# A change to a kernel

A Trainium2 kernel in raw Bass. Each change is traced through the code before it is run; then its result is given, and at the end why.

## The inputs

From the reference program:

~~~python
kernel_name = 'mk_prb_d2_jaxref_r8_1ff470'
~~~

The reference program's inputs, by name, type and shape:

~~~text
L0_attn_x: float32 [32, 256, 128]
L0_attn_Wq: float32 [128, 128]
L0_attn_bq: float32 [128]
L0_attn_Wk: float32 [128, 128]
L0_attn_bk: float32 [128]
L0_attn_Wv: float32 [128, 128]
L0_attn_bv: float32 [128]
L0_attn_Wo: float32 [128, 128]
L0_attn_bo: float32 [128]
L0_attn_g: float32 [16]
L0_attn_Wg1: float32 [64, 128]
L0_attn_bg1: float32 [64]
L0_attn_Wg2: float32 [16, 64]
L0_attn_bg2: float32 [16]
L0_ffn_Wr1: float32 [128, 32]
L0_ffn_br1: float32 [32]
L0_ffn_Wr2: float32 [32, 8]
L0_ffn_br2: float32 [8]
L0_ffn_Ws1: float32 [128, 512]
L0_ffn_bs1: float32 [512]
L0_ffn_Ws2: float32 [512, 128]
L0_ffn_bs2: float32 [128]
L0_ffn_We1: float32 [8, 128, 512]
L0_ffn_be1: float32 [8, 512]
L0_ffn_We2: float32 [8, 512, 128]
L0_ffn_be2: float32 [8, 128]
L1_attn_A_re: float32 [128, 64]
L1_attn_A_im: float32 [128, 64]
L1_attn_log_dt: float32 [128]
L1_attn_C_re: float32 [128, 64]
L1_attn_C_im: float32 [128, 64]
L1_attn_D: float32 [128]
L1_attn_W_out: float32 [128, 256]
L1_attn_b_out: float32 [256]
L1_attn_gamma: float32 [128]
L1_attn_beta: float32 [128]
L1_ffn_attn_nw: float32 [128]
L1_ffn_attn_nb: float32 [128]
L1_ffn_wg: float32 [128, 8]
L1_ffn_inter_w: float32 [8, 128, 512]
L1_ffn_inter_b: float32 [8, 512]
L1_ffn_output_w: float32 [8, 512, 128]
L1_ffn_output_b: float32 [8, 128]
L1_ffn_res_inter_w: float32 [128, 512]
L1_ffn_res_inter_b: float32 [512]
L1_ffn_res_output_w: float32 [512, 128]
L1_ffn_res_output_b: float32 [128]
L1_ffn_res_coef: float32 [128, 2]
~~~

## The kernel

This version passes the check below. Parts that the changes do not touch are left out, as marked.

~~~python
from contextlib import ExitStack, contextmanager
import numpy as np
import concourse.bass as bass
from concourse import mybir
F32 = mybir.dt.float32
F16 = mybir.dt.float16
ALU = mybir.AluOpType
ACT = mybir.ActivationFunctionType
AX = mybir.AxisListType
P = 128
B, T, D = 32, 256, 128
TOKENS = B * T
TILES = TOKENS // P
H, DK = 16, 8
HG = 64
E = 8
EA = E + 1
INTER = 512
KI = INTER // P
# ... lines 20 to 22 left out
GROUP = 4
GROUPS = TILES // GROUP
GN = GROUP * P
# ... lines 26 to 28 left out
LOW = 16
# ... lines 30 to 33 left out
LOT = 256
LOTS = (2 * TOKENS // LOT + E, TOKENS // LOT)
UNROLL = 4
# ... lines 37 to 39 left out
P_DOWN = INTER
P_BIAS = P_DOWN + KI * D
P_OUT = P_BIAS + KI
PACK = P_OUT + D
# ... lines 44 to 59 left out
    def __init__(self, engine, sem, first=0):
        self.engine, self.sem, self.first, self.n = engine, sem, first, 0
# ... lines 62 to 94 left out
def build(nc, a, out):
    with ExitStack() as ctx:
        def sb(name, shape, dt=F32):
            return ctx.enter_context(nc.sbuf_tensor(name, shape, dt))
        ps = ctx.enter_context(nc.psum_tensor("ps", [P, 8, 512], F32))
# ... lines 100 to 130 left out
        m["packs"] = sb("packs", [P, E, PACK])
# ... lines 132 to 135 left out
        with ExitStack() as layer:
            m["toeplitz"] = layer.enter_context(nc.sbuf_tensor("toeplitz", [P, LEAD, CH, T], F32))
            shared0_and_gate1(nc, a, m)
            middle(nc, a, m, out)
def first(nc, a, m, out):
    ps, cst, stream, xT, ident = m["ps"], m["cst"], m["stream"], m["xT"], m["ident"]
# ... lines 142 to 149 left out
    PRODUCT_BANK = (7, 5, 6, 7)
    LOADS = 8
    COUNTS = (1, 2)
    with ExitStack() as ctx:
# ... lines 154 to 172 left out
        hidden = sb("hidden", [HG + R1 + 1, 2, GN])
# ... lines 174 to 186 left out
        before = spare[:, n:2 * n].rearrange("p (e t) -> p e t", e=E)
# ... lines 188 to 191 left out
        sem, block = ctx.enter_context(stage(nc, "k_",
            ("s4_loaded", "cst_loaded", "rows_loaded", "w_loaded", "dt", "args", "expo", "sine", "pair", "pick",
                "dcol", "turned_pair", "copied", "product", "product_out", "zeroed", "cleaned", "blank", "chain",
                "ones", "power", "moments", "rstd", "xn_ready", "turned", "xT_ready", "hidden_ready", "relu_ready",
                "gelu_done", "logits", "routed", "weighed", "gate", "gated", "mask", "counts") + tuple(f"x{i}" for i in range(LOADS))))
# ... lines 197 to 201 left out
        def store_kernel(sp):
            sp.wait_ge(sem["product_out"], ROUNDS)
            for h in range(8):
                own = slice(LOW * h, LOW * h + LOW)
                sp.dma_start(m["kernel_dram"][h::8, 0:T].rearrange("g (i j) -> i g j", j=LOW),
                                 product[own, :, own]).then_inc(m["kernel_stored"], 16)
        @block.sync
        def _(sp):
            sp.dma_start(s4[:, :], a["s4"]).then_inc(sem["s4_loaded"], 16)
            for i in range(LOADS):
                some = slice(i * per_load, (i + 1) * per_load)
# ... lines 213 to 226 left out
        def _(pool):
# ... lines 228 to 236 left out
            pool.memset(hidden[HG + R1:HG + R1 + 1, :, :], 1.0).then_inc(sem["ones"], 1)
# ... lines 238 to 248 left out
        def _(act):
# ... lines 250 to 276 left out
            def take_xT(g):
                act.wait_ge(sem["turned"], g + 1)
                act.copy(xT[:, columns(g)], ps[:, g % 2, :]).then_inc(sem["xT_ready"], 1)
            def activate(g):
                u = g % 2
                act.wait_ge(sem["hidden_ready"], g + 1)
# ... lines 283 to 300 left out
            act.wait_ge(sem["routed"], 1)
# ... lines 302 to 304 left out
            act.wait_ge(sem["routed"], 2)
# ... lines 306 to 309 left out
        def _(dve):
            c = Chain(dve, sem["chain"])
            tt, ts, stt = dve.tensor_tensor, dve.tensor_scalar, dve.scalar_tensor_tensor
# ... lines 313 to 317 left out
            dve.tensor_copy(dcol[:, :, LOW - 1], skip.broadcast_to([P, 8])).then_inc(sem["dcol"], 1)
# ... lines 319 to 322 left out
            ts(decay[:, 1, :], are, dt1[:, :], float(LOW), ALU.mult, ALU.mult).then_inc(sem["args"], 1)
# ... lines 324 to 332 left out
            ts(phase[:, :, :], phase[:, :, :], edge, -edge, ALU.min, ALU.max).then_inc(sem["args"], 1)
# ... lines 334 to 379 left out
            def measure(g):
# ... lines 381 to 390 left out
                ts(rstd[:, u, :], mv[:, u, :, 1], EPS, None, ALU.add).then_inc(sem["moments"], 1)
# ... lines 392 to 398 left out
            def choose_first():
                c.link(dve.tensor_reduce(v[0][:, :], logits, AX.X, ALU.max))
                tt(z[:, :, :], logits, wide(v[0][:, :]), ALU.subtract).then_inc(sem["routed"], 1)
            def choose_two():
# ... lines 403 to 411 left out
                tt(v[2][:, :], v[1][:, :], v[0][:, :], ALU.subtract).then_inc(sem["routed"], 1)
# ... lines 413 to 435 left out
            def weigh_two():
                dve.wait_ge(sem["weighed"], 2)
                c.link(ts(v[3][:, :], v[2][:, :], 1.0, None, ALU.add))
# ... lines 439 to 442 left out
            wide = lambda t: t.unsqueeze(2).broadcast_to([P, TILES, E])
# ... lines 444 to 459 left out
            c.did(ts(m["gate"][:, :], m["gate"][:, :], gs[:, :], None, ALU.mult))
# ... lines 461 to 463 left out
        def _(pe):
# ... lines 465 to 474 left out
            def multiply(r):
# ... lines 476 to 478 left out
                for k in range(4):
                    g = 4 * r + k
                    bank = ps[:, PRODUCT_BANK[r], P * k:P * k + P]
                    lo, hi = (pairT[:, part, 8 * g:8 * g + 8, :].rearrange("p h i -> p (h i)") for part in range(2))
                    pe.matmul(bank, hi, lo, start=True, stop=False)
                    ins = pe.matmul(bank, pick[:, g, :, :].rearrange("p h i -> p (h i)"),
                                    dcol[:, :, :].rearrange("p h j -> p (h j)"), start=False, stop=True)
                ins.then_inc(sem["product"], 1)
            def turn(g):
# ... lines 488 to 492 left out
                ins.then_inc(sem["turned"], 1)
            def make_hidden(g):
# ... lines 495 to 498 left out
                pe.matmul(ps[0:HG + R1, 2 + u, :], w[:, :], xT[:, columns(g)], start=True, stop=True)\
                  .then_inc(sem["hidden_ready"], 1)
            def make_logits(g):
                u = g % 2
                pe.wait_ge(sem["relu_ready"], g + 1)
                for k in range(GROUP):
                    n = E * (g * GROUP + k)
                    ins = pe.matmul(ps[:, 4, n:n + E], hidden[HG:HG + R1 + 1, u, P * k:P * k + P],
# ... lines 507 to 529 left out
def first_of(c, dve, mask, value, best, tmp, jrev):
    wide = lambda t: t.unsqueeze(2).broadcast_to([P, TILES, E])
# ... lines 532 to 536 left out
def softmax_parts(c, dve, act_done, args_ready, logits, top, z, total):
    wide = lambda t: t.unsqueeze(2).broadcast_to(list(z.shape))
# ... lines 539 to 544 left out
def attention(nc, a, m):
    ps, stream, xT, ident, ident16 = m["ps"], m["stream"], m["xT"], m["ident"], m["ident16"]
    QUADS = H // 4
    OUT0, IN, PV, OUT1 = 4, 5, 6, 7
    with ExitStack() as ctx:
# ... lines 550 to 565 left out
        sem, block = ctx.enter_context(stage(nc, "a_",
            ("loaded", "v_zero", "v_ready", "qk_projected", "qk_ready", "v_projected", "v_taken", "squared", "summed",
                "seeds", "seeded", "newton", "rooted", "normal", "highs", "stacked", "q_turned", "k_turned", "q_taken", "k_taken", "scores",
                "probs", "pv", "oT_ready", "out_turned", "rsum", "on_ready", "on_turned", "onT_ready", "mixed", "added",
                "scattered")))
# ... lines 571 to 575 left out
        def _(sp):
            sp.dma_start(wqkv[:, :], a["wqkv"]).then_inc(sem["loaded"], 16)
            sp.dma_start(wo[:, :], a["wo"]).then_inc(sem["loaded"], 16)
            sp.dma_start(m["packs"][:, :, :], a["experts0"][:, 0:E, :]).then_inc(m["packs_loaded"], 16)
            sp.dma_start(m["pack0"][:, :], a["experts0"][:, E, :]).then_inc(m["pack0_loaded"], 16)
        @block.tensor
        def _(pe):
            def project_qk(b):
                if has(b - 3):
                    pe.wait_ge(sem["v_taken"], b - 2)
                elif b:
# ... lines 587 to 599 left out
            def turn_stack(which):
                bank = ps[:, IN, :].bitcast(F16)
                for g in range(4):
                    for t in range(2):
                        ins = pe.transpose(bank[:, g * T + t * P:g * T + t * P + P],
# ... lines 605 to 646 left out
            def turn_out(b):
                pe.wait_ge(sem["oT_ready"], 2 * b + 2)
                if b:
                    pe.wait_ge(sem["added"], b)
# ... lines 651 to 699 left out
            pe.wait_ge(sem["loaded"], 32)
# ... lines 701 to 725 left out
        def _(pool):
# ... lines 727 to 736 left out
            def scatter(b, n):
                pool.wait_ge(sem["probs"], b * PAIRS + 2 * n + 1)
                scatter_tile(pool, m, 0, 2 * b + n // 2, n % 2).then_inc(sem["scattered"], 16)
# ... lines 740 to 751 left out
            pool.wait_ge(sem["scattered"], 16 * 2 * TILES)
        @block.vector
        def _(dve):
# ... lines 755 to 761 left out
            def take_qk(b):
                dve.wait_ge(sem["qk_projected"], b + 1)
                wide = rows[:, R_BQKV:R_BQKV + 2 * D].unsqueeze(1).broadcast_to([P, 2, 2 * D])
                dve.tensor_tensor(qk[:, b % 2, :, :], ps[:, IN, :].rearrange("p (t n) -> p t n", t=2), wide, ALU.add)\
                   .then_inc(sem["qk_ready"], 1)
            def take_v(b):
# ... lines 768 to 770 left out
                wide = rows[:, R_BQKV + 2 * D:R_BQKV + 3 * D].rearrange("p (h d) -> p h d", d=DK)\
                    .unsqueeze(1).broadcast_to([P, 2, H, DK])
# ... lines 773 to 775 left out
            def squares(b):
# ... lines 777 to 779 left out
                dve.tensor_reduce(rn[:, b % 2, :], sq[:, :, :].rearrange("p t (h d) -> p (t h) d", d=DK),
                                  AX.X, ALU.add).then_inc(sem["summed"], 1)
            def seed(b):
                dve.wait_ge(sem["summed"], b + 1)
                first_guess(Chain(dve, sem["seeds"], b * SEED_STEPS), rn[:, b % 2, :], guess[:, :], root[:, b % 2, :])
                dve.engine_nop().then_inc(sem["seeded"], 1)
            def unit(b):
                dve.wait_ge(sem["rooted"], b + 1)
                dve.tensor_tensor(sq[:, :, :].rearrange("p t (h d) -> p (t h) d", d=DK),
                                  qk[:, b % 2, :, :].rearrange("p t (h d) -> p (t h) d", d=DK),
                                  root[:, b % 2, :].unsqueeze(2).broadcast_to([P, 4 * H, DK]),
                                  ALU.mult).then_inc(sem["normal"], 1)
            def halves():
                for which in range(2):
                    high = (slice(0, 4, 2), slice(0, 4, 3))[which]
                    low = (slice(1, 4, 2), slice(1, 3))[which]
                    for t in range(2):
                        wide = sq[:, t, D * which:D * which + D].rearrange("p (h d) -> p h d", d=DK)\
                            .unsqueeze(2).broadcast_to([P, H, 2, DK])
                        yield stack[which][:, t * H:t * H + H, :, :], high, low, wide
            def cut_high(b):
                dve.wait_ge(sem["normal"], b + 1)
# ... lines 802 to 806 left out
            def cut_low(b):
                dve.wait_ge(sem["highs"], b + 1)
                for s, high, low, wide in halves():
                    ins = dve.tensor_tensor(s[:, :, low, :], wide, s[:, :, 0:1, :].broadcast_to([P, H, 2, DK]),
# ... lines 811 to 817 left out
            def normalise(b):
                dve.wait_ge(sem["out_turned"], b + 1)
                o = [ps[:, bank, :].rearrange("p (h e) -> p h e", e=VW) for bank in (OUT0, OUT1)]
# ... lines 821 to 824 left out
                for t in range(2):
                    ins = dve.tensor_tensor(on[:, t, :].rearrange("p (h d) -> p h d", d=DK), o[t][:, :, 0:DK],
                                            rsum[:, t, :].unsqueeze(2).broadcast_to([P, H, DK]), ALU.mult)
# ... lines 828 to 832 left out
            def add(b):
                dve.wait_ge(sem["mixed"], b + 1)
                s = stream[:, 2 * b:2 * b + 2, :]
                dve.tensor_tensor(s, s, ps[:, OUT1, 0:T].rearrange("p (t d) -> p t d", d=D), ALU.add)\
                   .then_inc(sem["added"], 1)
# ... lines 838 to 872 left out
    pe.matmul(m["ps"][:, banks[1], :], ones[:, :], flat, start=True, stop=True).then_inc(sem["counts"], 1)
# ... lines 874 to 876 left out
        ins = dve.tensor_tensor_scan(before[:, e, :], ones[:, 0:TILES], totals[:, e, :], 0.0, ALU.mult, ALU.add)
# ... lines 878 to 886 left out
def grouped(nc, a, m, layer):
    ps, ident = m["ps"], m["ident"]
# ... lines 889 to 891 left out
    with ExitStack() as ctx:
        def sb(name, shape, dt=F32):
            return ctx.enter_context(nc.sbuf_tensor(f"{name}_{layer}", shape, dt))
        packs = m["packs"]
        own = sb("own", [P, UNROLL, PACK])
# ... lines 897 to 899 left out
        hidden = sb("slot_h", [P, 2, KI, LOT])
# ... lines 901 to 904 left out
        sem, block = ctx.enter_context(stage(nc, f"r{layer}_",
            ["loaded", "own_ready", "turned", "x_ready", "upped", "hidden_ready", "downed",
                "first_ready", "picked", "weight_ready", "biased", "y_ready", "y_seen", "y_free",
# ... lines 908 to 911 left out
        def _(sp):
            sp.dma_start(nwb[:, :], a["nwb"]).then_inc(sem["loaded"], 16)
            with sp.Fori(0, lots // UNROLL) as i:
                for j in range(UNROLL):
                    sp.wait_ge(sem["downed"], i * UNROLL + j + 1)
# ... lines 917 to 923 left out
        def _(dve):
            def get_own(t, j):
                dve.wait_ge(sem["downed"], t + 1)
                e = dve.value_load(m["table_int"][0:1, bass.ds(t, 1)], min_val=0, max_val=E - 1)
                dve.tensor_copy(own[:, j, :], packs[:, bass.ds(e, 1), :].rearrange("p e n -> p (e n)"))\
# ... lines 929 to 941 left out
            def take_x(t, j):
                dve.wait_ge(sem["turned"], t + 1)
# ... lines 944 to 949 left out
                ins.then_inc(sem["x_ready"], 1)
            def put_y(t, j):
                dve.wait_ge(sem["weight_ready"], t + UNROLL + 1)
                dve.wait_ge(sem["downed"], t + UNROLL + 1)
                dve.tensor_tensor(y[:, j, :, :], ps[:, 6 + j % 2, 0:HALVES * D].rearrange("p (h d) -> p h d", d=D),
                                  own[:, j, P_OUT:PACK].unsqueeze(1).broadcast_to([P, HALVES, D]),
# ... lines 956 to 959 left out
                ins.then_inc(sem["y_ready"], 1)
            dve.sem_inc(sem["x_ready"], 2)
            dve.sem_inc(sem["y_ready"], 2)
            dve.sem_inc(sem["weight_ready"], UNROLL)
            dve.wait_ge(sem["loaded"], 16)
# ... lines 965 to 967 left out
        def _(pool):
            pool.sem_inc(sem["y_free"], UNROLL)
            def send(t, j):
                pool.wait_ge(sem["y_ready"], t + 3)
# ... lines 972 to 982 left out
        def _(pe):
            pe.sem_inc(sem["downed"], UNROLL)
            pe.sem_inc(sem["upped"], 4)
            def turn(t, j):
                pe.wait_ge(sem[f"rows{j}"], rows_loaded(t, j))
                pe.wait_ge(sem["x_ready"], t + 1)
                for h in range(HALVES):
                    ins = pe.transpose(ps[:, 4 + j % 2, P * h:P * h + P], rows[:, j, h, 0:D], ident)
                ins.then_inc(sem["turned"], 1)
            def make_hidden(t, j):
                pe.wait_ge(sem["x_ready"], t + 3)
                pe.wait_ge(sem["own_ready"], t + 1)
                pe.wait_ge(sem["hidden_ready"], t + 1)
                for k in range(KI):
                    ins = pe.matmul(ps[:, 2 * (j % 2) + k // 2, (k % 2) * LOT:(k % 2) * LOT + LOT],
                                    own[:, j, P * k:P * k + P], xs[:, j % 2, :], start=True, stop=True)
                    if k % 2 == 1:
                        ins.then_inc(sem["upped"], 1)
            def make_out(t, j):
                pe.wait_ge(sem["hidden_ready"], t + 3)
                pe.wait_ge(sem["y_ready"], t + 1)
                for h in range(HALVES):
                    for k in range(KI):
                        n = INTER + D * k
                        ins = pe.matmul(ps[:, 6 + j % 2, P * h:P * h + P], hidden[:, j % 2, k, P * h:P * h + P],
                                        own[:, j, n:n + D], start=(k == 0), stop=(k == KI - 1))
                ins.then_inc(sem["downed"], 1)
            staggered(pe, [(turn, 0), (make_hidden, 1), (make_out, 2)], lots, UNROLL)
            pe.wait_ge(m["pack0_loaded"], 16)
            for g in range(2):
                for k in range(KI):
# ... lines 1014 to 1018 left out
        def _(act):
            act.sem_inc(sem["hidden_ready"], 2)
            def activate(t, j):
                act.wait_ge(sem["downed"], t + UNROLL - 1)
                for k in range(KI):
                    if k % 2 == 0:
                        act.wait_ge(sem["upped"], t * 2 + (k // 2 + 5))
                    ins = act.activation(hidden[:, j % 2, k, :],
                                         ps[:, 2 * (j % 2) + k // 2, (k % 2) * LOT:(k % 2) * LOT + LOT],
                                         act_func, bias=own[:, j, P_BIAS + k:P_BIAS + k + 1])
                ins.then_inc(sem["hidden_ready"], 1)
            staggered(act, [(activate, 0)], lots, UNROLL)
            act.wait_ge(m["pack0_loaded"], 16)
            for g in range(2):
                for k in range(KI):
                    act.wait_ge(sem["lead_upped"], g * KI + k + 1)
                    act.activation(m["h"][:, g, k, :], ps[:, k, :], ACT.Silu,
                                   bias=m["pack0"][:, P_BIAS + k:P_BIAS + k + 1]).then_inc(sem["lead_hidden"], 1)
def shared0_and_gate1(nc, a, m):
    ps, stream, xT, ident, z = m["ps"], m["stream"], m["xT"], m["ident"], m["xn"]
    pack = m["pack0"]
    BUFFERS = 2
    EARLY = 12
    with ExitStack() as ctx:
# ... lines 1043 to 1045 left out
        hidden = m["h"]
        result = sb("result", [P, GROUP, D])
        routed = sb("routed", [P, BUFFERS, 2, GROUP, D])
# ... lines 1049 to 1053 left out
        sem, block = ctx.enter_context(stage(nc, "e0_",
            ("loaded", "upped", "hidden_ready", "downed", "bias_ready", "summed", "chain", "consumed",
                "raised", "roots", "xn_ready", "z_ready", "turned", "aT_ready", "logits", "kept")
            + tuple(f"routed{u}" for u in range(BUFFERS))))
# ... lines 1058 to 1061 left out
        def _(sp):
            sp.dma_start(wg[:, :], a["wg"]).then_inc(sem["loaded"], 16)
            sp.dma_start(nwb[:, :], a["nwb"]).then_inc(sem["loaded"], 16)
            for g in range(GROUPS):
                if g >= BUFFERS:
                    sp.wait_ge(sem["consumed"], g - BUFFERS + 1)
                for c in range(2):
                    sp.dma_start(routed[:, g % BUFFERS, c, :, :], y[c][:, tiles(g), :])\
                      .then_inc(sem[f"routed{g % BUFFERS}"], 16)
# ... lines 1071 to 1073 left out
        def _(pool):
            def shift(g):
                pool.wait_ge(sem["kept"], g + 1)
                some = stream[:, tiles(g), :]
                pool.tensor_tensor(some, some, m["rows"][:, R_BETA:R_BETA + D].unsqueeze(1)
                                   .broadcast_to([P, GROUP, D]), ALU.add)
# ... lines 1080 to 1090 left out
        def _(pe):
            def make_hidden(g, ks):
                for k in ks:
                    if g:
                        pe.wait_ge(sem["hidden_ready"], (g - 1) * KI + k + 1)
                    pe.matmul(ps[:, k, :], pack[:, P * k:P * k + P], xT[:, columns(g)],
                              start=True, stop=True).then_inc(sem["upped"], 1)
            def make_out(g):
                pe.wait_ge(sem["hidden_ready"], (g + 1) * KI)
                if g:
                    pe.wait_ge(sem["summed"], g)
                for t in range(GROUP):
                    for k in range(KI):
                        n = P_DOWN + D * k
                        ins = pe.matmul(ps[:, 4, P * t:P * t + P], hidden[:, g % 2, k, P * t:P * t + P],
                                        pack[:, n:n + D], start=(k == 0), stop=(k == KI - 1))
                ins.then_inc(sem["downed"], 1)
            def turn(g):
# ... lines 1109 to 1112 left out
                    ins = pe.transpose(ps[:, 6, P * k:P * k + P], z[:, g * GROUP + k, :], ident)
                ins.then_inc(sem["turned"], 1)
            def make_logits(g):
                pe.wait_ge(sem["aT_ready"], g + 1)
                bank, g0 = (7, 0) if g < EARLY else (5, EARLY)
                for k in range(GROUP):
                    n = (E + 2) * ((g - g0) * GROUP + k)
                    first = g * GN + P * k
# ... lines 1121 to 1127 stand in the diff
                if g >= 2:
# ... lines 1129 to 1134 stand in the diff
                    make_out(g)
        @block.scalar
        def _(act):
            def activate(g, ks):
                if g >= 2 and 0 in ks:
                    act.wait_ge(sem["downed"], g - 1)
                for k in ks:
                    act.wait_ge(sem["upped"], g * KI + k + 1)
                    act.activation(hidden[:, g % 2, k, :], ps[:, k, :], ACT.Silu,
                                   bias=pack[:, P_BIAS + k:P_BIAS + k + 1]).then_inc(sem["hidden_ready"], 1)
            def normalise_again(g):
                act.wait_ge(sem["xn_ready"], g + 1)
                u = g % 2
                for k in range(GROUP):
                    ins = act.activation(z[:, g * GROUP + k, :], xn[:, u, k, :], ACT.Identity,
                                         bias=m["zero"][:, 0:1], scale=roots[:, u, 1, k:k + 1])
                ins.then_inc(sem["z_ready"], 1)
            def take_aT(g):
                act.wait_ge(sem["turned"], g + 1)
# ... lines 1154 to 1163 stand in the diff
                    activate(g + 1, range(2, KI))
                if 1 <= g <= GROUPS:
                    normalise_again(g - 1)
        @block.vector
        def _(dve):
            c = Chain(dve, sem["chain"])
            tt, ts = dve.tensor_tensor, dve.tensor_scalar
            def add_routed(g):
                r = routed[:, g % BUFFERS]
                dve.wait_ge(sem[f"routed{g % BUFFERS}"], 32 * (g // BUFFERS + 1))
                c.link(tt(r[:, 0], r[:, 0], r[:, 1], ALU.add))
                tt(stream[:, tiles(g), :], stream[:, tiles(g), :], r[:, 0], ALU.add).then_inc(sem["consumed"], 1)
            def normalise(g):
# ... lines 1177 to 1180 left out
                for k in range(GROUP):
                    ins = ts(xn[:, u, k, :], stream[:, g * GROUP + k, :], mv[:, u, k, 0:1],
# ... lines 1183 to 1187 left out
            def take_logits(bank, first, end):
                dve.wait_ge(sem["logits"], end)
                dve.tensor_copy(m["weights"][:, first * GROUP:end * GROUP, 0:E + 2],
                                ps[:, bank, 0:(end - first) * GROUP * (E + 2)].rearrange("p (k e) -> p k e", e=E + 2))
            def add_and_measure(g):
                u = g % 2
                dve.wait_ge(sem["downed"], g + 1)
                tt(result[:, :, :], ps[:, 4, :].rearrange("p (k d) -> p k d", d=D),
                   out_bias[:, :].unsqueeze(1).broadcast_to([P, GROUP, D]), ALU.add).then_inc(sem["summed"], 1)
                dve.wait_ge(sem["summed"], g + 1)
# ... lines 1198 to 1206 left out
                raised, own = spread[:, u, 0, :], spread[:, u, 1, :]
                c.link(ts(raised, mv[:, u, :, 1], EPS, None, ALU.add))
                c.link(dve.reciprocal(own, raised))
                c.link(tt(own, own, mv[:, u, :, 1], ALU.mult))
                ts(own, own, EPS_NW, None, ALU.add).then_inc(sem["raised"], 1)
            dve.wait_ge(m["pack0_loaded"], 16)
            tt(out_bias[:, :], pack[:, P_OUT:PACK], m["rows"][:, R_BO:R_BO + D], ALU.add)\
# ... lines 1214 to 1227 left out
        ins = dve.bn_stats(stats[:, k, :], tile_of(source, first + k))
# ... lines 1229 to 1232 left out
        ins = dve.bn_aggr(mv[:, k, :], stats[:, k, :])
# ... lines 1234 to 1248 left out
def middle(nc, a, m, out):
    ps, stream, xT, ident, rows, cst = m["ps"], m["stream"], m["xT"], m["ident"], m["rows"], m["cst"]
    weights, z0, toeplitz, pack = m["weights"], m["xn"], m["toeplitz"], m["pack0"]
    y = m["y"].rearrange("p (t h) -> p t h", h=D)
    CHUNKS, QUADS = D // CH, CH // 4
    SHARED_OUT = 3
    CONV, TURNED = (4, 5), (6, 7)
    GLU_TURN, GLU = (4, 7), (5, 6)
# ... lines 1257 to 1262 stand in the diff
        def sb(name, shape, dt=F32):
            return ctx.enter_context(nc.sbuf_tensor(name, shape, dt))
        hidden = m["h"]
        result = sb("result1", [P, GROUP, D])
        xc = sb("xc", [P, 2, CH, 2, B])
        yb = sb("yb", [P, 2, QUADS, T])
        w_out = sb("w_out", [P, 2 * D])
        nwb = sb("nwb1", [P, 2])
# ... lines 1271 to 1281 left out
        before = m["y"][:, 2048:2560].rearrange("p (e t) -> p e t", e=E)
# ... lines 1283 to 1287 left out
        n = ROW_BUFFERS * GROUP * ROW
        xs = xT[:, n:n + 2 * GN].rearrange("p (u n) -> p u n", u=2)
        n += 2 * GN
        routed = xT[:, n:n + SENDS * GN].rearrange("p (u k d) -> p u k d", u=SENDS, d=D)
        where = sb("where1", [P, SENDS, GROUP], mybir.dt.int32)
        share = sb("share1", [P, SENDS, GROUP])
        slots = m["slot_dram"][1][0:TOKENS, :].rearrange("(g p k) d -> g p (k d)", p=P, k=GROUP)
        final = out[0:TOKENS, :].rearrange("(t p) d -> p t d", p=P)
# ... lines 1296 to 1306 stand in the diff
            sp.dma_start(pack[:, :], a["experts1"][:, E, :]).then_inc(sem["loaded"], 16)
            sp.dma_start(w_out[:, :], a["w_out"]).then_inc(sem["loaded"], 16)
            sp.dma_start(nwb[:, :], a["nwb"]).then_inc(sem["loaded"], 16)
            for q in range(LEAD, CHUNKS):
                sp.wait_ge(sem["convolved"], q - LEAD + 1)
                load_toeplitz(sp, m, q)
            def store(g):
                sp.wait_ge(sem["added"], g + 1)
                sp.dma_start(final[:, tiles(g), :], stream[:, tiles(g), :]).then_inc(sem["stored"], 16)
            def load_rows(r):
                if r >= ROW_BUFFERS:
                    sp.wait_ge(sem["x_ready"], r - ROW_BUFFERS + 1)
                sp.dma_start(rows1[:, r % ROW_BUFFERS, :, :].rearrange("p k d -> p (k d)"), slots[r, :, :])\
                  .then_inc(sem[f"rows{r % ROW_BUFFERS}"], 16)
            def load_pack(e):
                sp.dma_start(m["packs"][:, e, :], a["experts1"][:, e, :]).then_inc(sem[f"pack{e}"], 16)
            for g in range(GROUPS - 6):
                store(g)
            sp.wait_ge(sem["scattered"], 16 * TILES)
            sp.wait_ge(sem["upped"], GROUPS // 2 * KI)
# ... lines 1327 to 1339 left out
            sp.wait_ge(sem["stored"], 16 * GROUPS)
        @block.gpsimd
        def _(pool):
            def take_chunk(q):
                if q >= 2:
                    pool.wait_ge(sem["convolved"], q - 1)
                for t in range(2):
                    ins = pool.tensor_tensor(
                        xc[:, q % 2, :, t, :], z0[:, t::2, q * CH:q * CH + CH].rearrange("p b c -> p c b"),
                        m["ratio"][:, t::2].unsqueeze(1).broadcast_to([P, CH, B]), ALU.mult)
                ins.then_inc(sem["xc_ready"], 1)
            def scatter(first, n):
                pool.wait_ge(sem["slots"], 1)
                for t in range(first, first + n):
                    scatter_tile(pool, m, 1, t, 0).then_inc(sem["scattered"], 16)
# ... lines 1355 to 1359 left out
            def add(g):
                pool.wait_ge(sem["scaled"], g + 1)
                pool.wait_ge(sem["evicted"], g + 1)
                some = stream[:, tiles(g), :]
                pool.tensor_tensor(some, some, z[:, g % 3, :, :], ALU.add).then_inc(sem["added"], 1)
# ... lines 1365 to 1374 left out
                if g >= 3:
                    add(g - 3)
                if done < TILES:
                    scatter(done, 3)
                    done += 3
                    if done + 3 > TILES:
                        scatter(done, TILES - done)
                        done = TILES
# ... lines 1383 to 1390 stand in the diff
            for j in range(SENDS):
                pool.wait_ge(sem[f"sent{j}"], 16 * GROUP * len(range(j, GROUPS, SENDS)))
        @block.tensor
        def _(pe):
            def convolve(q):
                pe.wait_ge(m[f"toeplitz{q % LEAD}"], 16 * (q // LEAD + 1))
                pe.wait_ge(sem["xc_ready"], q + 1)
                if q >= 2:
                    pe.wait_ge(sem["yb_ready"], q - 1)
                for k in range(QUADS):
                    bank = ps[:, CONV[q % 2], k * T:k * T + T]
                    for r in range(4):
                        pe.matmul(bank[32 * r:32 * r + 32, :], xc[:, q % 2, 4 * k + r, 0, :],
                                  toeplitz[:, q % LEAD, 4 * k + r, :], start=True, stop=False,
                                  tile_position=(0, 32 * r), skip_group_check=True)
                    for r in range(4):
                        ins = pe.matmul(bank[32 * r:32 * r + 32, 0:P], xc[:, q % 2, 4 * k + r, 1, :],
                                        toeplitz[:, q % LEAD, 4 * k + r, P:T], start=False, stop=True,
                                        tile_position=(0, 32 * r), skip_group_check=True)
                ins.then_inc(sem["convolved"], 1)
            def turn(q):
                pe.wait_ge(sem["yb_ready"], q + 1)
                if q < 2:
                    pe.wait_ge(sem["slots"], 1)
                else:
                    pe.wait_ge(sem["placed"], q - 1)
# ... lines 1417 to 1421 left out
                ins.then_inc(sem["turned"], 1)
            def make_hidden(g):
                r = g - GROUPS
                if g == 0:
                    pe.wait_ge(sem["loaded"], 48)
                if r >= 0:
                    pe.wait_ge(sem["x_ready"], r + 1)
                    pe.wait_ge(sem[f"pack{r // PER}"], 16)
                    own, x = m["packs"][:, r // PER, :], xs[:, r % 2, :]
                else:
                    own, x = pack, xT[:, g * GN:g * GN + GN]
                for k in range(KI):
                    n = g * KI + k
                    if n >= 3:
                        pe.wait_ge(sem["hidden_ready"], n - 2)
# ... lines 1437 to 1443 stand in the diff
                for t in range(GROUP):
# ... lines 1445 to 1452 stand in the diff
                    pe.wait_ge(sem["biased"], GROUPS)
                else:
                    pe.wait_ge(sem["x_ready"], r - 1)
                for k in range(GROUP):
                    ins = pe.transpose(ps[:, ROW_TURN[r % 2], P * k:P * k + P],
                                       rows1[:, r % ROW_BUFFERS, k, 0:D], ident)
                ins.then_inc(sem["rows_turned"], 1)
            def half(i):
# ... lines 1461 to 1473 stand in the diff
                if g >= 2:
                    pe.wait_ge(sem["yT_ready"], g - 1)
                for k in range(GROUP):
                    ins = pe.transpose(ps[:, GLU_TURN[g % 2], P * k:P * k + P], y[:, g * GROUP + k, :], ident)
                ins.then_inc(sem["y_turned"], 1)
            def project(g):
                pe.wait_ge(sem["yT_ready"], g + 1)
                if g:
# ... lines 1482 to 1509 left out
            for i in range(done, 2 * ALL):
                half(i)
        @block.scalar
        def _(act):
            def take_chunk(q):
                act.wait_ge(sem["convolved"], q + 1)
                if q >= 2:
                    act.wait_ge(sem["turned"], q - 1)
                act.copy(yb[:, q % 2, :, :], ps[:, CONV[q % 2], :].rearrange("p (j t) -> p j t", t=T)[:, :, ::-1])\
                   .then_inc(sem["yb_ready"], 1)
# ... lines 1520 to 1526 stand in the diff
                    act.activation(hidden[:, g % 2, k, :], ps[:, n % 3, :], ACT.Gelu_apprx_tanh,
                                   bias=own[:, P_BIAS + k:P_BIAS + k + 1]).then_inc(sem["hidden_ready"], 1)
            def half(i):
                if i == 0:
                    activate(0)
                elif i % 2 and i < 2 * ALL - 1:
                    activate((i + 1) // 2)
            def take_yT(g):
# ... lines 1535 to 1537 left out
                else:
                    act.wait_ge(sem["convolved"], CHUNKS)
# ... lines 1540 to 1545 left out
            def normalise(g):
                u = g % 3
                act.wait_ge(sem["offset"], g + 1)
                if g >= 3:
                    act.wait_ge(sem["added"], g - 2)
# ... lines 1551 to 1553 left out
                ins.then_inc(sem["normal"], 1)
# ... lines 1555 to 1558 left out
            act.wait_ge(sem["loaded"], 48)
# ... lines 1560 to 1584 left out
            for i in range(done + 1, 2 * ALL):
                half(i)
        @block.vector
        def _(dve):
            c = Chain(dve, sem["chain"])
            tt, ts, stt = dve.tensor_tensor, dve.tensor_scalar, dve.scalar_tensor_tensor
            wide = lambda t: t.unsqueeze(2).broadcast_to([P, TILES, E])
            def choose():
                jrev = cst[:, C_JREV:C_JREV + E].unsqueeze(1).broadcast_to([P, TILES, E])
# ... lines 1594 to 1599 left out
                c.did(ts(rowbuf[:, :, ROW_E1], v[1], -1.0, float(E), ALU.mult, ALU.add))
                c.did(ts(rowbuf[:, :, ROW_ID], token, float(TOKENS), None, ALU.add))
# ... lines 1602 to 1607 left out
                c.link(ts(v[3], v[2], float(CAP), None, ALU.is_lt))
# ... lines 1609 to 1615 left out
                c.link(ts(place, place, float(CAP), None, ALU.is_lt))
# ... lines 1617 to 1621 left out
            def put_chunk(q):
                dve.wait_ge(sem["turned"], q + 1)
# ... lines 1624 to 1627 left out
                ins.then_inc(sem["placed"], 1)
            def evict(g):
                dve.wait_ge(sem["downed"], g + 1)
                if g:
                    dve.wait_ge(sem["evicted"], g)
                tt(result[:, :, :], ps[:, SHARED_OUT, :].rearrange("p (k d) -> p k d", d=D),
                   pack[:, P_OUT:PACK].unsqueeze(1).broadcast_to([P, GROUP, D]), ALU.add).then_inc(sem["summed"], 1)
                dve.wait_ge(sem["summed"], g + 1)
# ... lines 1636 to 1643 left out
            def take_rows(r):
                dve.wait_ge(sem["rows_turned"], r + 1)
                if r >= 2:
                    dve.wait_ge(sem["upped"], (GROUPS + r - 1) * KI)
                if r >= SENDS:
                    dve.wait_ge(sem[f"sent{r % SENDS}"], 16 * GROUP * (r // SENDS))
                some = rows1[:, r % ROW_BUFFERS, :, :]
                area = float(BLANK * P * (r // 2 % SPARE))
                dve.tensor_copy(share[:, r % SENDS, :], some[:, :, ROW_DW])
                c.link(stt(place1[:, :], some[:, :, ROW_W2], -area, some[:, :, ROW_ID], ALU.mult, ALU.add))
                ts(where[:, r % SENDS, :], place1[:, :], -float(TOKENS), None, ALU.add)
# ... lines 1655 to 1670 stand in the diff
                    dve.wait_ge(sem["normal"], g - 2)
                tt(glu[:, g % 3, :, :], ps[:, GLU[0]:GLU[0] + 2, :].rearrange("p k (j d) -> p (k j) d", d=2 * D),
                   rows[:, R_BOUT:R_BOUT + 2 * D].unsqueeze(1).broadcast_to([P, GROUP, 2 * D]), ALU.add)\
                    .then_inc(sem["biased"], 1)
            def gate_and_measure(g):
                u = g % 3
                dve.wait_ge(sem["tanh"], g + 1)
                value = glu[:, u, :, 0:D]
# ... lines 1679 to 1687 left out
                ts(rstd[:, u, :], mv[:, u, :, 1], 4 * EPS, None, ALU.add).then_inc(sem["raised"], 1)
# ... lines 1689 to 1693 left out
            def scale(g):
                dve.wait_ge(sem["normal"], g + 1)
                tt(z[:, g % 3, :, :], z[:, g % 3, :, :],
                   rows[:, R_GAMMA:R_GAMMA + D].unsqueeze(1).broadcast_to([P, GROUP, D]), ALU.mult)\
                    .then_inc(sem["scaled"], 1)
            c.did(dve.memset(zeros[:, :], 0.0))
            choose()
            dve.wait_ge(sem["loaded"], 48)
# ... lines 1702 to 1748 left out
def arrange(i):
# ... lines 1750 to 1753 left out
    def pack(up, shared_up, down, shared_down, bias, shared_bias, out, shared_out):
        up = np.concatenate([up, shared_up[None]]).transpose(1, 0, 2)
        down = np.concatenate([down, shared_down[None]]).reshape(EA, KI, P, D).transpose(2, 0, 1, 3)
        bias = np.concatenate([bias, shared_bias[None]]).reshape(EA, KI, P).transpose(2, 0, 1)
        out = np.broadcast_to(np.concatenate([out, shared_out[None]])[None], (P, EA, D))
        return np.concatenate([up, down.reshape(P, EA, KI * D), bias, out], axis=2)
    r = {
        "x": f("L0_attn_x").reshape(TOKENS, D),
        "cst": constants(),
        "rows": np.broadcast_to(np.concatenate([
# ... lines 1764 to 1774 left out
        "experts0": pack(*(f("L0_ffn_" + n) for n in ("We1", "Ws1", "We2", "Ws2", "be1", "bs1", "be2", "bs2"))),
# ... lines 1776 to 1778 left out
        "experts1": pack(*(f("L1_ffn_" + n) for n in ("inter_w", "res_inter_w", "output_w", "res_output_w",
# ... lines 1780 to 1793 left out
~~~

## The check

Each version is built for the chip and then run in the instruction-level simulator with its race detector on. The run must end, and the outputs must be finite and agree with the reference within bounds. A version can fail by a data race, a semaphore race, a deadlock, NaN or inf, wrong values, a read of memory that it has not written, or a refusal by the build. The simulator fills memory that was never written with NaN and refuses most reads of bytes that still belong to an earlier tile.

## Change 1, to the kernel above

~~~diff
--- before.py
+++ after.py
@@ -1121,7 +1121,6 @@
                     ins = pe.matmul(ps[:, bank, n:n + E + 2], xT[:, first:first + P], wg[:, :], start=True, stop=True)
                 ins.then_inc(sem["logits"], 1)
             pe.sem_inc(sem["upped"], 2 * KI)
-            pe.wait_ge(sem["loaded"], 32)
             for g in range(GROUPS + 2):
                 if 2 <= g + 1 < GROUPS:
                     make_hidden(g + 1, range(0, 2))
@@ -1129,6 +1128,8 @@
                     turn(g - 2)
                 if 2 <= g + 1 < GROUPS:
                     make_hidden(g + 1, range(2, KI))
+                if g == 2:
+                    pe.wait_ge(sem["loaded"], 32)
                 if g >= 2:
                     make_logits(g - 2)
                 if g < GROUPS:
@@ -1154,10 +1155,11 @@
                 act.activation(xT[:, columns(g)], ps[:, 6, :], ACT.Identity, bias=nwb[:, 1:2],
                                scale=nwb[:, 0:1]).then_inc(sem["aT_ready"], 1)
             act.sem_inc(sem["hidden_ready"], 2 * KI)
-            act.wait_ge(sem["loaded"], 32)
             for g in range(GROUPS + 2):
                 if 2 <= g + 1 < GROUPS:
                     activate(g + 1, range(0, 2))
+                if g == 2:
+                    act.wait_ge(sem["loaded"], 32)
                 if g >= 2:
                     take_aT(g - 2)
                 if 2 <= g + 1 < GROUPS:
@@ -1257,6 +1259,7 @@
     COUNTS = (6, 7)
     ROW_TURN = (4, 5)
     ROW_BUFFERS, SENDS = 3, 6
+    TILE_OUT = (3, 6, 7)
     ALL = 2 * GROUPS
     PER = GROUPS // E
     with ExitStack() as ctx:
@@ -1296,11 +1299,11 @@
         sem, block = ctx.enter_context(stage(nc, "m_",
             tuple(f"rows{j}" for j in range(ROW_BUFFERS)) + tuple(f"sent{j}" for j in range(SENDS)) +
             tuple(f"pack{e}" for e in range(E)) +
-            ("stored", "rows_turned", "x_ready", "y_biased", "y_ready", "loaded", "xc_ready", "convolved", "yb_ready", "turned", "placed",
+            ("stored", "rows_turned", "x_ready", "loaded", "xc_ready", "convolved", "yb_ready", "turned", "placed",
                 "upped", "hidden_ready", "downed", "summed", "evicted",
                 "args", "expo", "mask", "counts", "chain", "slots", "zeros",
                 "y_turned", "yT_ready", "projected", "biased", "tanh", "gated", "stats", "raised", "rstd", "offset",
-                "normal", "scaled", "added", "scattered")))
+                "normal", "scaled", "added", "scattered", "tile_downed", "tile_summed", "tile_ready")))
         tiles = lambda g: slice(g * GROUP, g * GROUP + GROUP)
         @block.sync
         def _(sp):
@@ -1383,8 +1386,8 @@
             pool.wait_ge(sem["scattered"], 16 * TILES)
             pool.wait_ge(sem["stored"], 16 * GROUPS)
             for r in range(GROUPS):
-                pool.wait_ge(sem["y_ready"], r + 1)
-                for k in range(GROUP):
+                for k in range(GROUP):
+                    pool.wait_ge(sem["tile_ready"], r * GROUP + k + 1)
                     pool.indirect_dma_start(
                         out, bass.IndirectOffsetOnAxis(ap=where[:, r % SENDS, k:k + 1], axis=0),
                         routed[:, r % SENDS, k, :], None, compute_op=ALU.add).then_inc(sem[f"sent{r % SENDS}"], 16)
@@ -1437,7 +1440,6 @@
                     pe.matmul(ps[:, n % 3, :], own[:, P * k:P * k + P], x,
                               start=True, stop=True).then_inc(sem["upped"], 1)
             def make_out(g):
-                own = m["packs"][:, (g - GROUPS) // PER, :] if g >= GROUPS else pack
                 pe.wait_ge(sem["hidden_ready"], (g + 1) * KI)
                 if g:
                     pe.wait_ge(sem["summed"], g)
@@ -1445,8 +1447,24 @@
                     for k in range(KI):
                         n = P_DOWN + D * k
                         ins = pe.matmul(ps[:, SHARED_OUT, P * t:P * t + P], hidden[:, g % 2, k, P * t:P * t + P],
-                                        own[:, n:n + D], start=(k == 0), stop=(k == KI - 1))
+                                        pack[:, n:n + D], start=(k == 0), stop=(k == KI - 1))
                 ins.then_inc(sem["downed"], 1)
+            def make_tiles(r):
+                g = GROUPS + r
+                own = m["packs"][:, r // PER, :]
+                pe.wait_ge(sem["hidden_ready"], (g + 1) * KI)
+                if r == 0:
+                    pe.wait_ge(sem["summed"], GROUPS)
+                for t in range(GROUP):
+                    i = r * GROUP + t
+                    if i >= len(TILE_OUT):
+                        pe.wait_ge(sem["tile_summed"], i - len(TILE_OUT) + 1)
+                    bank = ps[:, TILE_OUT[i % len(TILE_OUT)], 0:P]
+                    for k in range(KI):
+                        n = P_DOWN + D * k
+                        ins = pe.matmul(bank, hidden[:, g % 2, k, P * t:P * t + P], own[:, n:n + D],
+                                        start=(k == 0), stop=(k == KI - 1))
+                    ins.then_inc(sem["tile_downed"], 1)
             def turn_rows(r):
                 pe.wait_ge(sem[f"rows{r % ROW_BUFFERS}"], 16 * (r // ROW_BUFFERS + 1))
                 if r < 2:
@@ -1461,13 +1479,15 @@
                 if i == 0:
                     make_hidden(0)
                 elif i == 2 * ALL - 1:
-                    make_out(ALL - 1)
+                    make_tiles(GROUPS - 1)
                 elif i % 2:
                     make_hidden((i + 1) // 2)
                     if GROUPS <= (i + 1) // 2 + 1 < ALL:
                         turn_rows((i + 1) // 2 + 1 - GROUPS)
+                elif i // 2 - 1 < GROUPS:
+                    make_out(i // 2 - 1)
                 else:
-                    make_out(i // 2 - 1)
+                    make_tiles(i // 2 - 1 - GROUPS)
             def turn_y(g):
                 if g == 0:
                     pe.wait_ge(sem["placed"], CHUNKS)
@@ -1520,7 +1540,9 @@
             def activate(g):
                 own = m["packs"][:, (g - GROUPS) // PER, :] if g >= GROUPS else pack
                 if g >= 2:
-                    act.wait_ge(sem["downed"], g - 1)
+                    act.wait_ge(sem["downed"], min(g - 1, GROUPS))
+                    if g > GROUPS + 1:
+                        act.wait_ge(sem["tile_downed"], (g - 1 - GROUPS) * GROUP)
                 for k in range(KI):
                     n = g * KI + k
                     act.wait_ge(sem["upped"], n + 1)
@@ -1655,16 +1677,14 @@
                 ts(xs[:, r % 2, :], ps[:, ROW_TURN[r % 2], :], nwb[:, 0:1], nwb[:, 1:2], ALU.mult, ALU.add)\
                     .then_inc(sem["x_ready"], 1)
             def put_y(r):
-                dve.wait_ge(sem["downed"], GROUPS + r + 1)
-                some = routed[:, r % SENDS, :, :]
-                tt(some, ps[:, SHARED_OUT, :].rearrange("p (k d) -> p k d", d=D),
-                   m["packs"][:, r // PER, P_OUT:PACK].unsqueeze(1).broadcast_to([P, GROUP, D]), ALU.add)\
-                    .then_inc(sem["summed"], 1)
-                dve.wait_ge(sem["summed"], GROUPS + r + 1)
-                for k in range(GROUP):
-                    ins = ts(routed[:, r % SENDS, k, :], routed[:, r % SENDS, k, :],
-                             share[:, r % SENDS, k:k + 1], None, ALU.mult)
-                ins.then_inc(sem["y_ready"], 1)
+                own = m["packs"][:, r // PER, P_OUT:PACK]
+                for k in range(GROUP):
+                    i = r * GROUP + k
+                    some = routed[:, r % SENDS, k, :]
+                    dve.wait_ge(sem["tile_downed"], i + 1)
+                    tt(some, ps[:, TILE_OUT[i % len(TILE_OUT)], 0:P], own, ALU.add).then_inc(sem["tile_summed"], 1)
+                    dve.wait_ge(sem["tile_summed"], i + 1)
+                    ts(some, some, share[:, r % SENDS, k:k + 1], None, ALU.mult).then_inc(sem["tile_ready"], 1)
             def add_bias(g):
                 dve.wait_ge(sem["projected"], g + 1)
                 if g >= 3:
~~~

### Trace

1. Hunks in order.
- PE in `shared0_and_gate1`: the `loaded` wait of 32 moves from before the loop to g == 2, after `turn` and the second `make_hidden`, before `make_logits(0)`.
- ACT there: the same wait moves to g == 2, before `take_aT(0)`.
- `middle`: new `TILE_OUT = (3, 6, 7)`, naming PSUM banks.
- Semaphores: `y_biased` and `y_ready` go; `tile_downed`, `tile_summed`, `tile_ready` come.
- Pool: one wait per tile on `tile_ready`, instead of one per r on `y_ready`.
- PE: `make_out` keeps only the shared expert (`pack`); new `make_tiles(r)` uses three banks, one tile per bank.
- `half`: chooses between `make_out` and `make_tiles`.
- ACT `activate`: waits `downed` capped at GROUPS, then `tile_downed`.
- DVE `put_y`: add, wait, scale, per tile.

2. Moved `loaded` on PE. Which reads need it? `wg` is read in `make_logits`, `ps[:, bank, n:n + E + 2], xT[...], wg[:, :]`, first called as `make_logits(0)` at g = 2. At g = 1 `make_hidden(2, ...)` runs, reading `pack` and `xT`. `pack` is `m["pack0"]`, and PE already ran `pe.wait_ge(m["pack0_loaded"], 16)` in `grouped`. `turn(0)` reads `z` and `ident`. No read of `wg` precedes the wait.

3. Moved `loaded` on ACT. `nwb` is read by `take_aT`, first called at g = 2, directly after the new wait. `activate(2, ...)` and `activate(3, range(0, 2))` read `pack`; `normalise_again(0)` at g = 1 reads `m["zero"]` and `roots`. The two input DMAs still give exactly 32. Closed.

4. Sizes: TILES = 64, GROUPS = 16, ALL = 32, PER = 2, KI = 4. `half` on PE: i = 2 gives `make_out(0)`, i = 32 gives i//2 - 1 = 15, `make_out(15)`; i = 34 gives `make_tiles(0)`, i = 62 gives `make_tiles(14)`, i = 63 gives `make_tiles(15)`. Every group is made once.

5. Are banks 6 and 7 free at `make_tiles(0)`? Earlier users are `COUNTS`, `TURNED`, `GLU = (5, 6)` and `GLU_TURN = (4, 7)`. `turn_rows(0)` is issued at (i + 1)//2 + 1 = 16, so i = 29, before i = 34 on the same engine. For r < 2 it waits `pe.wait_ge(sem["biased"], GROUPS)`, and `biased` is incremented by the DVE add that reads banks 5 and 6. The sixteenth increment covers the last read of bank 6. Bank 7 holds `turn_y` results read by ACT; `project(g)` waits `yT_ready` at g + 1, and `biased` 16 is impossible before `project(15)`, so PE passed `yT_ready` 16. `turn_y(0)` waits `placed` CHUNKS for the chunk copies. Both banks are idle.

6. Bank 3: `make_out(15)` is read by `evict(15)`, which makes `summed` 16. `if r == 0: pe.wait_ge(sem["summed"], GROUPS)` covers tile 0. `make_out(g)` for g ≤ 15 waits for g; `evict` supplies one each. Closed.

7. Bank reuse. Tiles 0, 1, 2 use banks 3, 6, 7. Tile 3 uses bank 3 and waits `tile_summed` ≥ 1, the DVE read of tile 0. Tile 31 uses bank 6 (31 % 3 = 1) and waits 29, the read of tile 28 (28 % 3 = 1). Tile 63 uses bank 3, waits 61, the read of tile 60. So PE never writes a bank while DVE reads it, which the Trainium skill says would raise a bank collision. ACT reads banks 0 to 2 and row turns use 4 and 5. Each bank has one open group with `start=(k == 0)`, so no other partial sum has its bits cleared.

8. `hidden` reuse on ACT. Slot g % 2 was last read for g - 2. g = 17: `downed` 16 means `make_out(15)` is done. g = 18: `downed` 16 plus `tile_downed` 4, the end of `make_tiles(0)`. g = 31: `tile_downed` 56, the end of `make_tiles(13)`, which is group 29. Exact. `downed` tops out at 16 and the cap `min(g - 1, GROUPS)` respects that.

9. `put_y`. The `tt` takes one PSUM input [128, 128] and one SBUF input `packs[:, r // PER, P_OUT:PACK]`, 128 wide since PACK - P_OUT = D; output is fp32 SBUF. It is legal for VectorE, with one PSUM tensor only. The pack bytes: PE waited `pack{r // PER}` in `make_hidden`, and `tile_downed` follows that. The in-place `ts` reads `some` after `dve.wait_ge(sem["tile_summed"], i + 1)`, so the same-engine read-after-write is covered by a semaphore. `share` was written by an earlier instruction of the same FIFO engine; the wait on a later instruction's completion orders that too.

10. Pool. For r, k it waits `tile_ready` r*4 + k + 1, incremented by the `ts` of exactly that tile. `where` was written earlier on DVE in `take_rows(r)`. Reuse of `routed`, `where` and `share` at r ≥ 6 is held by `sent{r % SENDS}` at 64 * (r // 6) in `take_rows`; Pool still issues four DMAs of 16 per r, so 64 per use. Closed.

11. Does the finer handshake make a cycle? Formerly the output of group r needed only the previous `put_y`; now tile 3 of r needs DVE to have entered `put_y(r)`. PE issues `make_hidden(17 + r)`, `turn_rows(r + 2)`, then `make_tiles(r)`. So `take_rows` up to r + 2 may safely stand before `put_y(r)` on DVE: its `rows_turned` is r + 3, and its `upped` wait is (17 + r) * 4, meaning group 16 + r, both earlier on PE. A DVE order with `take_rows(r + 3)` ahead of `put_y(r)` would close a cycle, since `turn_rows(r + 3)` comes after `make_tiles(r)`. The DVE main order (1702 to 1748) is left out, so this cannot be closed on printed lines.

12. ACT side of the same question: `activate(18)` needs `tile_downed` 4, hence `put_y(0)` begun. `activate(18)` is at i = 35 on ACT. PE cannot finish half 29 before `biased` 16, so halves past 29 come after the last projection on PE. Where ACT's own GLU work (1560 to 1584) ends is left out; nothing printed puts it after i = 35.

13. Stale names: printed users of `y_ready` in `middle` and of `downed` beyond 16 are all rewritten. `y_biased` has no printed user. SP lines 1327 to 1339 are left out; the printed loaders use `x_ready` and `upped`, untouched. The semaphore count rises by one.

14. Weighing: every printed count closes. The riskiest new access is the write to banks 6 and 7, closed by `biased` GROUPS in `turn_rows(0)` and `yT_ready` in `project`. The remaining doubt is a deadlock through the unseen DVE order, for which no printed line speaks. The forecast is a pass.

Verdict before the run: it passes the check (chance of passing: 80 in 100).

### Result

The version passed the check. It also gave the right result on a Trainium2 chip.

## Why change 1 passed

A near version deadlocked:

~~~text
DeadlockException: Deadlock detected!
simulate(): machine quiescent with 9 timeline(s) still parked — deadlock:
  The program has branches, so an instruction said to be still to come may never run.
  Core 0: ACT is stuck at I-13980 (EventSemaphore, just before kernel.py:1547): m_downed (Sem136) is 16 and must be >= 17. Everything found on this core that adds to it has run; PE I-13024 (Matmult, kernel.py:1449) is the last in program order.
[cut]
~~~

From that version to this one:

~~~diff
--- before.py
+++ after.py
@@ -1541,5 +1541,7 @@
                 own = m["packs"][:, (g - GROUPS) // PER, :] if g >= GROUPS else pack
                 if g >= 2:
-                    act.wait_ge(sem["downed"], g - 1)
+                    act.wait_ge(sem["downed"], min(g - 1, GROUPS))
+                    if g > GROUPS + 1:
+                        act.wait_ge(sem["tile_downed"], (g - 1 - GROUPS) * GROUP)
                 for k in range(KI):
                     n = g * KI + k
~~~

The near version broke at ACT's wait before it reuses `hidden[:, g % 2, k, :]`. `half` now sends routed groups to `make_tiles`, which increments `tile_downed`; `make_out` runs only for groups 0 to 15. So `downed` ends at 16.

The near version kept `act.wait_ge(sem["downed"], g - 1)`. At g = 17 that asks for 16 and is met; at g = 18 it asks for 17. The message prints this: `m_downed (Sem136) is 16 and must be >= 17`, with every increment found already run.

`min(g - 1, GROUPS)` caps the wait at what exists. `act.wait_ge(sem["tile_downed"], (g - 1 - GROUPS) * GROUP)` names the slot's last reader directly: 4 at g = 18, after all of `make_tiles(0)`, which reads group 16 in slot 0; 56 at g = 31, after `make_tiles(13)`, group 29. PE issues `make_hidden(g)` after that reader, and the Trainium skill's PSUM page says that matmuls complete in program order, so the `upped` wait orders this reuse too. A cap without the second wait is not run.

The rule comes from the code and the message: a wait must not exceed the increments its semaphore can receive. The rotating banks hold too: tile i waits for `tile_summed` i - 2, the DVE read of tile i - 3.

The trace in hindsight. The forecast was right. Step 8 decided it: it recounts `downed` to 16 and pairs `tile_downed` with the earlier slot's reader, 4 at g = 18 and 56 at g = 31. 

Step 14 named banks 6 and 7 as the riskiest access, while the near run failed at the `activate` wait that step 8 had already closed.

Steps 11 and 12 rested on left-out lines: the DVE main order and ACT lines 1560 to 1584. The pass, in the simulator and on the chip, shows no deadlock from either in those runs. Step 13 left the unseen SP lines open; the pass shows no stall there either.

To carry over. When part of a loop's work moves to a new producer with a new semaphore, recount the old semaphore's final value against every wait on it, and check that the reuse of each shared buffer slot is still ordered behind the moved work that reads it.
